# A change to a kernel

A Trainium2 kernel in raw Bass. Each change is traced through the code before it is run; then its result is given, and at the end why.

## The inputs

The reference program's inputs, by name, type and shape:

~~~text
x: float32 [6250, 128]
src: int32 [106250]
dst: int32 [106250]
edge_attr_20: float32 [106250, 20]
edge_weight: float32 [106250]
L0_gnn_phi_w1: float32 [3, 256, 256]
L0_gnn_phi_b1: float32 [3, 256]
L0_gnn_phi_w2: float32 [3, 256, 128]
L0_gnn_phi_b2: float32 [3, 128]
L0_gnn_psi_w1: float32 [3, 128, 256]
L0_gnn_psi_b1: float32 [3, 256]
L0_gnn_psi_w2: float32 [3, 256, 128]
L0_gnn_psi_b2: float32 [3, 128]
L0_gnn_proj_w: float32 [128, 128]
L0_gnn_proj_b: float32 [128]
L1_gnn_W_in2f: float32 [128, 128]
L1_gnn_W_f1: float32 [20, 128]
L1_gnn_b_f1: float32 [128]
L1_gnn_W_f2: float32 [128, 128]
L1_gnn_b_f2: float32 [128]
L1_gnn_W_o1: float32 [128, 128]
L1_gnn_b_o1: float32 [128]
L1_gnn_W_o2: float32 [128, 128]
L1_gnn_b_o2: float32 [128]
~~~

## The kernel

This version passes the check below. Parts that the changes do not touch are left out, as marked.

~~~python
import numpy as np
import concourse.bass as bass
from concourse import mybir
from contextlib import ExitStack
F32 = mybir.dt.float32
BF16 = mybir.dt.bfloat16
I32 = mybir.dt.int32
ALU = mybir.AluOpType
ACT = mybir.ActivationFunctionType
P = 128
NODES, EDGES, D, H, RBF, LAYERS = 6250, 106250, 128, 256, 20, 3
TILES = 4
GROUP = TILES * P
UNROLL = 4
GROUPS = -(-EDGES // (GROUP * UNROLL)) * UNROLL
AHEAD = 4
TABLE = (GROUPS + AHEAD) * TILES
WIN = 42
WIN3 = 3 * WIN
CHUNK = 512
CHUNKS = -(-NODES // CHUNK)
NPAD = CHUNK * CHUNKS
CT = CHUNK // P
NB = -(-NODES // P)
# ... lines 25 to 28 left out
PER_CHUNK = STEPS // CHUNKS
# ... lines 30 to 39 left out
def build(nc, xT, xN, src, dst, rcut, fT, phi_w1, phi_b1, phi_w2, phi_b2, psi_w1, psi_b1, psi_w2,
          psi_b2, psi_b2_last, proj_w, proj_b, w_in2f, w_f1, b_f1, w_f2, b_f2, w_o1, b_o1, w_o2, b_o2, out):
    ctx = ExitStack()
    with ctx:
# ... lines 44 to 47 left out
        def sem(name):
            return ctx.enter_context(nc.semaphore(name))
# ... lines 50 to 53 left out
        rel_d = nc.dram_tensor("relative_targets", [GROUPS + AHEAD, GROUP], BF16, kind="Internal").ap()
        sorted_d = nc.dram_tensor("sorted_messages", [(SPARE + NB) * GROUP, ROW], F32, kind="Internal").ap()
        w1 = sb("w1", [P, LAYERS, 2 * H])
# ... lines 57 to 59 left out
        b1_bc = sb("b1_bc", [P, LAYERS, H])
# ... lines 61 to 74 left out
        bf2_row = sb("bf2_row", [P, D])
        bf2_3 = sb("bf2_3", [P, D], BF16)
        first_row = sb("first_row", [P, P])
        ones = sb("ones", [P, P])
        ones_b = sb("ones_b", [P, P], BF16)
        ident = sb("ident", [P, P])
# ... lines 81 to 83 left out
        dst_f = sb("dst_f", [P, TABLE])
        base_i = sb("base_i", [1, GROUPS + AHEAD], I32)
        outside = sb("outside", [P, 1])
        outside_i = sb("outside_i", [P, 1], I32)
        far_i = sb("far_i", [P, 3], I32)
        far_f = sb("far_f", [P, 4])
# ... lines 90 to 93 left out
        G = sb("G", [P, UNROLL, TILES * H])
# ... lines 95 to 98 left out
        M = sb("M", [P, 2, TILES * H])
        agg = sb("agg", [P, 3, NPAD])
        inv = sb("inv", [P, NPAD])
        hT = sb("hT", [P, NPAD])
# ... lines 103 to 108 left out
        rstd = sb("rstd", [P, CHUNKS * CT])
        x1 = inv[:, :].rearrange("p (t d) -> p t d", d=D)
        rel_w = inv[:, 0:REL_BLOCKS * P // 2].bitcast(BF16).rearrange("p (b e) -> p b e", e=P)
        node_i = inv[:, 3 * GROUP:3 * GROUP + 1].bitcast(I32)
        m_b = G[:, 0, 0:CHUNK]
        t_b = G[:, 0, CHUNK:2 * CHUNK]
        u_b = G[:, 1, :].rearrange("p (h n) -> p h n", h=2)
        r_b = G[:, 2, 0:CHUNK]
        xres = G[:, 2, CHUNK:2 * CHUNK]
        h_b = G[:, 3, 0:CHUNK]
# ... lines 119 to 126 stand in the diff
        y_b = x_b
        far_B = G[:, 0, 0:H]
        far_A3 = G[:, 1, 0:3 * H // 2].bitcast(BF16).rearrange("p (c f) -> p c f", c=3)
        far_hf3 = G[:, 1, 0:3 * D // 2].bitcast(BF16).rearrange("p (c f) -> p c f", c=3)
        far_hot = G[:, 2, 0:CHUNK]
        far_iota = G[:, 3, 0:CHUNK]
        far_m = M[:, 0, 0:H]
        far_hf = M[:, 0, 0:D]
        zone = agg[:, 1:3, :].rearrange("p a n -> p (a n)")
        taken = [0]
        def part(n, dt=F32):
            at = taken[0]
# ... lines 139 to 172 left out
        PX = ps("PX", [P, 4, 512])
        PO = ps("PO", [P, 2, 512])
        PT = ps("PT", [P, 2, 512])
        tab_bank = [PO, PT]
        s_w = sem("weights_in")
        s_tab = sem("edge_tables_in")
        s_pool0 = sem("pool_constants")
        s_c = sem("vector_constants")
        s_bb = sem("bases_spread")
        s_bf2 = sem("bias_split_step")
        s_os = sem("outside_step")
        s_osum = sem("outside_summed")
        s_far_dst = sem("far_dst_in")
        s_far_idx = sem("far_indices")
# ... lines 187 to 209 left out
        s_zero = sem("agg_zeroed")
        s_z = sem("z_ready")
        s_t = sem("vector_step")
        s_m = sem("mean_ready")
# ... lines 214 to 220 stand in the diff
        s_prc = sem("projection_copied")
# ... lines 222 to 229 stand in the diff
        s_y = sem("y_ready")
        s_var = sem("variances_ready")
# ... lines 232 to 277 left out
        s_o2 = sem("o2_ready")
        s_oy = sem("residual_added")
# ... lines 280 to 286 stand in the diff
            return eng.value_load(outside_i[0:1, 0:1], min_val=0, max_val=P * TABLE) > 0
        chunk = lambda k: bass.ds(k * CHUNK, CHUNK)
        @block.sync
# ... lines 290 to 300 stand in the diff
                (pw[:, :], proj_w), (pb_col[:, :], proj_b),
                (win2f[:, :], w_in2f), (wf1[:, :], w_f1), (wf2[:, :], w_f2),
                (wo1[:, :], w_o1), (wo2[:, :], w_o2), (bf1_col[:, :], b_f1), (bo1_col[:, :], b_o1),
                (bo2_bc[:, :], b_o2.to_broadcast([P, D])),
                (c2_bc[:, :], psi_b2_last.to_broadcast([P, D])),
# ... lines 306 to 309 left out
            assert len(loads) == N_W
            for to, of in loads:
                sp.dma_start(to, of).then_inc(s_w, 16)
            sp.wait_ge(s_pool0, 1)
            sp.dma_start(bf2_row[0:3, :], b_f2.to_broadcast([3, D])).then_inc(s_w, 16)
            def store_tables(n, k):
                for half in range(2):
                    q = (n * CHUNKS + k) * 2 + half
                    r = k * CT + 2 * half
                    sp.wait_ge(s_bev, q + 1)
                    sp.dma_start(B_d[n][bass.ds(r * P, 2 * P), :].rearrange("(t p) f -> p t f", p=P),
                                 Bst[:, half, :, :]).then_inc(s_store[half], 16)
# ... lines 322 to 327 left out
            def stored(eng, n):
                for half in range(2):
                    eng.wait_ge(s_store[half], (n + 1) * CHUNKS * 32)
            def load_window(l, g, u):
# ... lines 332 to 336 left out
                sp.dma_start(A3[:, u, 0:width], table[bass.ds(b * 3, WIN3), :]).then_inc(s_win[u], 16)
            def load_rel(g, u):
                sp.dma_start(rel[:, u, :], rel_d[bass.ds(g, 1), :].to_broadcast([WIN3, GROUP])).then_inc(s_rel[u], 16)
            with nc.allow_non_contiguous_dma(reason="rows of a table"):
                sp.wait_ge(s_relw, 2)
                by_tile = rel_d.rearrange("g (j e) -> (g j) e", e=P)
                full = TABLE - REL_REST
                sp.dma_start(by_tile[0:full, :].rearrange("(b p) e -> p b e", p=P),
                             rel_w[:, 0:full // P, :]).then_inc(s_relst, 16)
                sp.dma_start(by_tile[full:TABLE, :], rel_w[0:REL_REST, full // P, :]).then_inc(s_relst, 16)
                sp.wait_ge(s_relst, 32)
                for c in range(2):
# ... lines 349 to 355 stand in the diff
                        load_window(l, u, u)
                        load_rel(u + 2, (u + 2) % UNROLL)
# ... lines 358 to 361 left out
                    with sp.If(any_outside(sp)):
                        sp.wait_ge(s_acc, (l + 1) * GROUPS)
                        with sp.Fori(1, EDGE_TILES + 1, 1) as t:
                            sp.wait_ge(s_far_idx, l * EDGE_TILES + t)
                            sp.dma_start(far_i[:, 0:1], dst[:, bass.ds(t - 1, 1)]).then_inc(s_far_dst, 16)
# ... lines 367 to 428 left out
        def _(pool):
            pool.memset(bf2_row[:, :], 0.0).then_inc(s_pool0, 1)
            pool.memset(first_row[:, :], 0.0).then_inc(s_pool0, 1)
            pool.memset(ident[:, :], 0.0).then_inc(s_pool0, 1)
            pool.memset(ones[:, :], 1.0).then_inc(s_pool0, 1)
# ... lines 434 to 443 left out
            pool.affine_select(out=below[:, :], in_=below[:, :], compare_op=ALU.is_ge, fill=0.0,
                               base=-1, pattern=[[1, P]], channel_multiplier=-1).then_inc(s_pool0, 1)
            pool.affine_select(out=not_below[:, :], in_=not_below[:, :], compare_op=ALU.is_ge, fill=0.0,
                               base=0, pattern=[[-1, P]], channel_multiplier=1).then_inc(s_pool0, 1)
# ... lines 448 to 462 stand in the diff
                    c = l * GROUPS + i * UNROLL + u
                    if u % 2 == 0:
                        pool.wait_ge(s_idx, l * (GROUPS // 2) + i * 2 + u // 2 + (1 if l < LAYERS else 3))
                    if l < LAYERS and not (isinstance(c, int) and c < UNROLL):
# ... lines 467 to 470 left out
                    for j in range(TILES):
                        at = bass.IndirectOffsetOnAxis(ap=idx[:, u * TILES + j:u * TILES + j + 1], axis=0)
                        if l < LAYERS:
                            pool.indirect_dma_start(
                                out=G[:, u, j * H:(j + 1) * H], out_offset=None, in_=B_d[l][:, :], in_offset=at).then_inc(s_G[u], 16)
# ... lines 476 to 482 stand in the diff
                    pool.wait_ge(s_store[half], (l + 1) * CHUNKS * 32)
                rows_in_out(l, 0)
                with pool.Fori(1, GROUPS // UNROLL, 1) as i:
                    rows_in_out(l, i)
                with pool.If(any_outside(pool)):
                    pool.wait_ge(s_acc, (l + 1) * GROUPS)
                    pool.iota(far_iota, pattern=[[1, CHUNK]], base=0, channel_multiplier=0,
                              allow_small_or_imprecise_dtypes=True).then_inc(s_far_iota, 1)
                    with pool.Fori(0, EDGE_TILES, 1) as t:
                        pool.wait_ge(s_far_idx, l * EDGE_TILES + t + 2)
# ... lines 493 to 514 left out
            def mask_prefixes(k, first=False):
                for n in range(PER_CHUNK):
                    at = k * PER_CHUNK + n
# ... lines 518 to 520 left out
                    pool.tensor_tensor(out=picked[:, n % 2, :, :], in0=one_bucket[:, n % 4, :, :],
                                       in1=prefix[:, n % 2, :].unsqueeze(1).to_broadcast([P, STEP, NB]),
                                       op=ALU.mult).then_inc(s_mul, 1)
                pool.wait_ge(s_hs, 3 * k + 3)
                pool.tensor_tensor(out=H3st[:, :, 2, :], in0=xres_t, in1=H3st[:, :, 1, :],
                                   op=ALU.subtract).then_inc(s_hlo, 1)
# ... lines 527 to 530 left out
            with pool.If(any_outside(pool)):
                pool.wait_ge(s_xres, 32 * CHUNKS)
                with pool.Fori(0, EDGE_TILES, 1) as t:
                    pool.wait_ge(s_far_idx, LAYERS * EDGE_TILES + t + 2)
# ... lines 535 to 541 left out
            with pool.Fori(1, GROUPS // UNROLL, 1) as i:
                rows_in_out(LAYERS, i)
# ... lines 544 to 558 stand in the diff
                act.activation(M[:, u % 2, :], M[:, u % 2, :], ACT.Relu).then_inc(s_M, 1)
            def node_step(l, k, first=False):
# ... lines 561 to 564 left out
                if l == 0:
                    act.wait_ge(s_pr, k + 1)
                    if not first:
                        act.wait_ge(s_h, k)
                    act.activation(xres, PX[:, 1, :], ACT.Copy).then_inc(s_prc, 1)
# ... lines 570 to 589 stand in the diff
                with act.Fori(1, GROUPS // UNROLL, 1) as i:
                    for u in range(UNROLL):
                        edge_step(l, i * UNROLL + u, u)
                node_step(l, 0, first=True)
                with act.Fori(1, CHUNKS, 1) as k:
                    node_step(l, k)
# ... lines 596 to 607 stand in the diff
                for n in range(PER_CHUNK):
                    at = k * PER_CHUNK + n
                    act.wait_ge(s_pre, at + 1)
                    if not (first and n < 2):
                        act.wait_ge(s_mul, at - 1)
                    act.activation(prefix[:, n % 2, :], PX[:, 3, 0:NB], ACT.Copy).then_inc(s_ps, 1)
                    to = act.value_load(zero_list[0:1, bass.ds(at, 1)], min_val=0, max_val=SPARE + NB - 1)
                    act.dma_start(sorted_d[bass.ds(to * GROUP, GROUP), :].rearrange("(t p) w -> p t w", p=P),
                                  zero_rows.unsqueeze(1).to_broadcast([P, TILES, ROW])).then_inc(s_clear, 16)
# ... lines 617 to 671 left out
            act.wait_ge(s_var, 2)
# ... lines 673 to 705 stand in the diff
                pe.wait_ge(s_hot, c + 1)
                if not (isinstance(c, int) and c < 2):
                    pe.wait_ge(s_acc, c - 1)
                for h in range(2):
                    for j in range(TILES):
                        mm = pe.matmul(PO[:, s, h * WIN:(h + 1) * WIN], M[:, s, j * H + h * P:j * H + (h + 1) * P],
                                       hot[:, u4, j, :], start=(j == 0), stop=(j == TILES - 1))
                if l == 0:
                    for j in range(TILES):
                        mm = pe.matmul(PO[:, s, 2 * WIN:3 * WIN], ones_b[:, :],
                                       hot[:, u4, j, :].bitcast(BF16)[:, 1::2],
                                       start=(j == 0), stop=(j == TILES - 1))
                mm.then_inc(s_seg, 1)
            def edge_step(l, i, u, first=False):
# ... lines 720 to 724 left out
                for j in range(TILES):
                    mm = pe.matmul(PX[:, 2 * (u % 2) + j // 2, (j % 2) * H:(j % 2 + 1) * H],
# ... lines 727 to 730 left out
            def edge_sums(l, k):
                for h in range(2):
                    mm = pe.matmul(PX[:, 0, :], w2[:, l, h, :], agg[:, h, chunk(k)], start=h == 0, stop=h == 1)
                mm.then_inc(s_z, 1)
            def node_step(l, k, first=False, last=False):
# ... lines 736 to 739 left out
                for h in range(2):
                    mm = pe.matmul(PX[:, 1 + h, :], v1[:, l, h * P:(h + 1) * P], m_b, start=True, stop=True)
                mm.then_inc(s_u, 1)
# ... lines 743 to 745 left out
                if l == 0:
                    pe.matmul(PX[:, 1, :], pw[:, :], hT[:, chunk(k)], start=True, stop=True).then_inc(s_pr, 1)
                if l < LAYERS - 1 and not first:
                    tables(l + 1, k - 1)
                if l < LAYERS - 1:
                    for h in range(2):
                        mm = pe.matmul(PX[:, 3, :], v2[:, l, h, :], u_b[:, h, :], start=h == 0, stop=h == 1)
                else:
                    if not first:
                        pe.wait_ge(s_y, k)
                    for t in range(CT):
                        for h in range(2):
# ... lines 758 to 768 stand in the diff
                for u in range(UNROLL):
# ... lines 770 to 775 left out
                with pe.If(any_outside(pe)):
                    sums = 3 if l == 0 else 2
                    with pe.Fori(0, EDGE_TILES, 1) as t:
                        with pe.Fori(0, CHUNKS, 1) as k:
                            n = (l * EDGE_TILES + t) * CHUNKS + k
                            pe.wait_ge(s_far_hot, n + 1)
                            for h in range(2):
                                mm = pe.matmul(PX[:, h, :], far_m[:, h * P:(h + 1) * P], far_hot,
                                               start=True, stop=True)
                            if l == 0:
                                mm = pe.matmul(PX[:, 2, :], ones[:, :], far_hot, start=True, stop=True)
                            mm.then_inc(s_far_seg, 1)
# ... lines 788 to 813 left out
            def sort_step(n, s):
                pe.wait_ge(s_ob, n + 1)
                for t in range(STEP):
                    mm = pe.matmul(PX[:, 3, 0:NB], below[:, :], one_bucket[:, s, t, :],
# ... lines 818 to 820 left out
                for t in range(STEP):
                    mm = pe.matmul(PX[:, 3, 0:NB], not_below[:, :], one_bucket[:, s, t, :],
                                   start=False, stop=True, skip_group_check=True)
                mm.then_inc(s_cum, 1)
            with pe.Fori(0, CHUNKS, 1) as k:
                pe.wait_ge(s_x1, k + 1)
                for t in range(CT):
                    mm = pe.transpose(PX[:, 0, t * P:(t + 1) * P], x_b[:, t * D:(t + 1) * D], ident[:, :])
                mm.then_inc(s_x1p, 1)
                for n in range(PER_CHUNK):
                    if n == 2:
                        pe.wait_ge(s_x1T, k + 1)
                        for t in range(CT):
                            mm = pe.matmul(PX[:, 1, t * D:(t + 1) * D], m_b[:, t * P:(t + 1) * P], win2f[:, :],
# ... lines 835 to 837 left out
            def filter_step(i, u):
# ... lines 839 to 849 left out
                for j in range(TILES):
                    mm = pe.matmul(PO[:, u % 2, j * D:(j + 1) * D], hotT[:, u % 2, j * P:(j + 1) * P],
# ... lines 852 to 857 left out
                for j in range(TILES):
                    mm = pe.matmul(PX[:, 2 + u % 2, j * D:(j + 1) * D], sp_b[:, u % 2, j * P:(j + 1) * P],
# ... lines 860 to 870 left out
            def sum_sorted(i, u):
# ... lines 872 to 875 left out
                for j in range(TILES):
                    mm = pe.matmul(PX[:, u % 3, 0:P], sorted_rows[:, u, j, 0:D], hot128[:, u % 2, j, :],
# ... lines 878 to 885 left out
            def out_hidden(k):
                pe.matmul(PX[:, 0, :], wo1[:, :], agg[:, 0, chunk(k)], start=True, stop=True).then_inc(s_o1, 1)
            def out_product(k, first=False):
# ... lines 889 to 891 left out
                for t in range(CT):
                    mm = pe.matmul(PX[:, 3, t * D:(t + 1) * D], sp_b[:, 0, t * P:(t + 1) * P], wo2[:, :],
                                   start=True, stop=True)
                mm.then_inc(s_o2, 1)
# ... lines 896 to 904 left out
                out_product(k)
# ... lines 906 to 917 stand in the diff
                ins.then_inc(s_bf2, 1)
                dve.wait_ge(s_bf2, bf2_steps[0])
# ... lines 920 to 970 stand in the diff
                    dve.tensor_copy(far_i[:, 2:3], src_t[:, bass.ds(t, 1)])
                dve.tensor_scalar(far_i[:, 1:2], far_i[:, 0:1], 0, None, ALU.max)
            def far_edges(l):
                with dve.If(any_outside(dve)):
                    dve.wait_ge(s_acc, (l + 1) * GROUPS)
                    dve.wait_ge(s_far_iota, l + 1)
                    with dve.Fori(0, EDGE_TILES, 1) as t:
# ... lines 978 to 981 left out
                        dve.tensor_scalar(far_f[:, 1:2], dst_f[:, bass.ds(t, 1)], 0.0, None,
                                          ALU.is_lt).then_inc(s_far_step, 1)
                        dve.wait_ge(s_far_step, step + 1)
                        dve.scalar_tensor_tensor(out=far_f[:, 2:3], in0=dst_f[:, bass.ds(t, 1)],
                                                 scalar=float(WIN), in1=far_f[:, 1:2],
                                                 op0=ALU.is_ge, op1=ALU.add).then_inc(s_far_step, 1)
# ... lines 988 to 1003 left out
                        with dve.Fori(0, CHUNKS, 1) as k:
# ... lines 1005 to 1010 left out
                            for h in range(3 if l == 0 else 2):
                                part_sum = agg[:, h, bass.ds(k * CHUNK, CHUNK)]
                                last = dve.tensor_tensor(out=part_sum, in0=part_sum, in1=PX[:, h, :], op=ALU.add)
                            last.then_inc(s_far_acc, 1)
                            dve.wait_ge(s_far_acc, m + 1)
            def far_filter_rows():
                def tile(t):
                    far_indices(LAYERS * EDGE_TILES + t, t, by_source=False)
                    dve.tensor_copy(far_f[:, 0:1], far_i[:, 0:1]).then_inc(s_far_idx, 1)
                    dve.wait_ge(s_far_rows[LAYERS], 16 * (t + 1))
                    if not (isinstance(t, int) and t < 1):
# ... lines 1022 to 1027 left out
                    dve.wait_ge(s_far_hf, t + 1)
                with dve.If(any_outside(dve)):
# ... lines 1030 to 1052 stand in the diff
                if not (isinstance(c, int) and c < 2):
                    dve.wait_ge(s_X, c - 1)
                dve.tensor_scalar(hotT[:, u % 2, :], rel[:, u % UNROLL, :], node_of[0:WIN3, :], None,
                                  ALU.is_equal).then_inc(s_hotT, 1)
            def build_hot(c, g, u4):
                if not (isinstance(c, int) and c < UNROLL):
                    dve.wait_ge(s_seg, c - UNROLL + 1)
                dve.tensor_tensor(out=hot[:, u4, :, :],
                                  in0=iota1[:, :].unsqueeze(1).to_broadcast([P, TILES, WIN]),
                                  in1=dst_f[:, bass.ds(g * TILES, TILES)].unsqueeze(2).to_broadcast([P, TILES, WIN]),
# ... lines 1063 to 1092 left out
            def statistics(k, n):
                for t in range(CT):
                    last = dve.bn_stats(st4[:, t, :], y_b[:, t * D:(t + 1) * D])
# ... lines 1096 to 1125 left out
            def normalise(k, tiles):
                for t in range(tiles):
                    row = inv[:, bass.ds((k * CT + t) * D, D)]
                    last = dve.tensor_scalar(row, row, mean[:, bass.ds(k * CT + t, 1)],
                                             rstd[:, bass.ds(k * CT + t, 1)], ALU.subtract, ALU.mult)
                return last
            def means(l, k):
                kk = l * CHUNKS + k
                dve.wait_ge(s_z, kk + 1)
                dve.scalar_tensor_tensor(out=t_b, in0=agg[:, 2, chunk(k)], scalar=b2_col[:, l:l + 1],
                                         in1=PX[:, 0, :], op0=ALU.mult, op1=ALU.add).then_inc(s_t, 1)
                dve.wait_ge(s_t, 1 + kk + 1)
                dve.tensor_tensor(out=m_b, in0=t_b, in1=inv[:, chunk(k)], op=ALU.mult).then_inc(s_m, 1)
            def node_step(l, k, first=False, last=False):
                kk = l * CHUNKS + k
                if not last:
                    if l == 0:
                        dve.wait_ge(s_inv, k + 2)
# ... lines 1144 to 1150 stand in the diff
                    if l == 0:
                        if not first:
                            dve.wait_ge(s_keep, k)
                        dve.wait_ge(s_prc, k + 1)
                        dve.scalar_tensor_tensor(out=h_b, in0=xres, scalar=pb_col[:, 0:1],
                                                 in1=r_b, op0=ALU.add, op1=ALU.add).then_inc(s_h, 1)
                    else:
                        dve.wait_ge(s_keep, CHUNKS)
                        dve.tensor_tensor(out=h_b, in0=hT[:, chunk(k)], in1=r_b, op=ALU.add).then_inc(s_h, 1)
                    if l == 0 and not (isinstance(k, int) and k >= CHUNKS - 2):
                        dve.reciprocal(inv[:, bass.ds((k + 2) * CHUNK, CHUNK)],
                                       inv[:, bass.ds((k + 2) * CHUNK, CHUNK)]).then_inc(s_inv, 1)
                else:
# ... lines 1164 to 1166 left out
                    dve.tensor_tensor(out=by_node(r_b), in0=by_node(PX[:, 3, :]),
                                      in1=c2_bc[:, :].unsqueeze(1).to_broadcast([P, CT, D]),
                                      op=ALU.add).then_inc(s_r, 1)
                    dve.wait_ge(s_r, kk + 1)
# ... lines 1171 to 1184 stand in the diff
                    edge_step(l, 0, u, behind=u >= 2)
                with dve.Fori(1, GROUPS // UNROLL, 1) as i:
# ... lines 1187 to 1191 left out
                if l == 0:
                    dve.wait_ge(s_acc, GROUPS)
                    dve.tensor_scalar(inv[:, :], agg[:, 2, :], 1.0, None, ALU.max).then_inc(s_t, 1)
                    dve.wait_ge(s_t, 1)
                if l == 0:
                    for k in range(2):
                        dve.reciprocal(inv[:, chunk(k)], inv[:, chunk(k)]).then_inc(s_inv, 1)
# ... lines 1199 to 1201 left out
                with dve.Fori(1, CHUNKS - 2, 1) as k:
                    node_step(l, k)
# ... lines 1204 to 1210 stand in the diff
                normalise(k, CT).then_inc(s_nx, 1)
                dve.wait_ge(s_nx, k + 1)
                dve.tensor_copy(x_b, inv[:, chunk(k)]).then_inc(s_x1, 1)
# ... lines 1214 to 1217 left out
            def remainder(k):
                dve.wait_ge(s_hs, 3 * k + 1)
                dve.tensor_tensor(out=xres_t, in0=hf, in1=H3st[:, :, 0, :], op=ALU.subtract).then_inc(s_hs, 1)
# ... lines 1221 to 1247 left out
            for b in range(NB):
                dve.tensor_scalar(same_b, bucket_b, float(b), 0.0, ALU.is_equal, ALU.add,
                                  accum_out=many[:, b:b + 1]).then_inc(s_cnt, 1)
# ... lines 1251 to 1261 left out
            after(dve.tensor_tensor(out=starts, in0=summed, in1=groups_b, op=ALU.subtract))
            after(dve.tensor_scalar(starts, starts, float(GROUP), None, ALU.mult))
# ... lines 1264 to 1270 stand in the diff
            after(dve.scalar_tensor_tensor(out=head, in0=head, scalar=float(SPARE), in1=iota_b[:, :],
                                           op0=ALU.add, op1=ALU.add))
# ... lines 1273 to 1277 left out
            dve.tensor_scalar(M[0:NB, 0, 0:SORTED], iota_t[0:NB, :], col_end[0:NB, :], None,
                              ALU.is_ge).then_inc(s_mask, 1)
# ... lines 1280 to 1304 left out
            def steps_of_chunk(k, first=False, last=False):
                for n in range(PER_CHUNK):
                    at = k * PER_CHUNK + n
# ... lines 1308 to 1452 left out
~~~

## The check

Each version is built for the chip and then run in the instruction-level simulator with its race detector on. The run must end, and the outputs must be finite and agree with the reference within bounds. A version can fail by a data race, a semaphore race, a deadlock, NaN or inf, wrong values, a read of memory that it has not written, or a refusal by the build. The simulator fills memory that was never written with NaN and refuses most reads of bytes that still belong to an earlier tile.

## Change 1, to the kernel above

~~~diff
--- before.py
+++ after.py
@@ -119,8 +119,7 @@
         x_b = G[:, 3, CHUNK:2 * CHUNK]
         xres_t = xres.rearrange("p (t d) -> p t d", d=D)
         Bst = M[:, :, 0:2 * H].rearrange("p s (t f) -> p s t f", t=2)
-        Af = M[:, 0, 2 * H:4 * H].rearrange("p (t f) -> p t f", t=2)
-        Ar = M[:, 1, 2 * H:4 * H].rearrange("p (t f) -> p t f", t=2)
+        Ar = M[:, :, 2 * H:4 * H].rearrange("p s (t f) -> p s t f", t=2)
         A3st = sb("A3st", [P, 2, 2, 3, H], BF16)
         H3st = A3st[:, 0, :, :, :].rearrange("p t c f -> p (t c f)").rearrange(
             "p (t c f) -> p t c f", t=CT, c=3)
@@ -214,7 +213,6 @@
         s_u = sem("u_ready")
         s_ur = sem("u_relu")
         s_v = sem("v_ready")
-        s_x0 = sem("x_chunk_copied")
         s_r = sem("psi_relu_ready")
         s_inv = sem("inverse_counts")
         s_pr = sem("residual_projected")
@@ -222,8 +220,12 @@
         s_h = sem("h_ready")
         s_tp = sem("table_product")
         s_bev = sem("B_rows_copied")
-        s_at = sem("A_split_step")
-        s_am = sem("A_two_parts")
+        s_at = sem("A_first_part")
+        s_ar = sem("A_remainder")
+        s_am = sem("A_second_part")
+        s_first = sem("first_weights_in")
+        s_xT = sem("x_columns_in")
+        s_w1 = sem("phi_weights_ready")
         s_lo = sem("A_third_part")
         s_store = [sem(f"table_stored{i}") for i in range(2)]
         s_xres = sem("x_rows_in")
@@ -280,7 +282,8 @@
         s_y2 = sem("y2_ready")
         s_norm = sem("rows_normed")
         s_out = sem("rows_out")
-        N_W = 24
+        N_W = 23
+        EARLY = 2 * CHUNK
         block = ctx.enter_context(nc.Block())
         def any_outside(eng):
             eng.wait_ge(s_os, 6)
@@ -290,11 +293,15 @@
         def _(sp):
             sp.dma_start(src_t[:, :], src).then_inc(s_tab, 16)
             sp.dma_start(G[:, 0, 0:TABLE].bitcast(I32), dst).then_inc(s_tab, 16)
-            sp.dma_start(hT[:, :], xT).then_inc(s_tab, 16)
+            sp.dma_start(w1[:, 0, 0:H], phi_w1[0, 0:P, :]).then_inc(s_first, 16)
+            sp.dma_start(w1[:, 0, H:2 * H], phi_w1[0, P:2 * P, :]).then_inc(s_first, 16)
+            sp.dma_start(hT[:, 0:EARLY], xT[:, 0:EARLY]).then_inc(s_first, 16)
+            sp.dma_start(b1_bc[:, :, :], phi_b1.rearrange("(a l) f -> a l f", a=1).to_broadcast(
+                [P, LAYERS, H])).then_inc(s_first, 16)
+            sp.dma_start(hT[:, EARLY:NPAD], xT[:, EARLY:NPAD]).then_inc(s_xT, 16)
             loads = [
-                (w1[:, :, 0:H], phi_w1[:, 0:P, :].rearrange("l p f -> p l f")),
-                (w1[:, :, H:2 * H], phi_w1[:, P:2 * P, :].rearrange("l p f -> p l f")),
-                (b1_bc[:, :, :], phi_b1.rearrange("(a l) f -> a l f", a=1).to_broadcast([P, LAYERS, H])),
+                (w1[:, 1:LAYERS, 0:H], phi_w1[1:LAYERS, 0:P, :].rearrange("l p f -> p l f")),
+                (w1[:, 1:LAYERS, H:2 * H], phi_w1[1:LAYERS, P:2 * P, :].rearrange("l p f -> p l f")),
                 (v1[:, :, :], psi_w1.rearrange("l p f -> p l f")),
                 (b2_col[:, :], phi_b2), (c2_col[:, :], psi_b2),
                 (c1_col[:, :, :], psi_b1),
@@ -349,7 +356,7 @@
                     load_rel(c, c)
                 with sp.Fori(0, CHUNKS, 1) as k:
                     store_tables(0, k)
-                sp.wait_ge(s_c, 6)
+                sp.wait_ge(s_c, 5)
                 for l in range(LAYERS):
                     stored(sp, l)
                     for u in range(UNROLL):
@@ -448,15 +455,18 @@
             pool.affine_select(out=ident[:, :], in_=ident[:, :], compare_op=ALU.not_equal, fill=1.0,
                                base=0, pattern=[[-1, P]], channel_multiplier=1).then_inc(s_pool0, 1)
             pool.memset(first_row[0:1, :], 1.0).then_inc(s_pool0, 1)
-            pool.memset(agg[:, :, :], 0.0).then_inc(s_zero, 1)
             last_row = pool.alloc_register("last_row")
             row_before = pool.alloc_register("row_before")
             pool.reg_mov(row_before, NPAD - 2)
+            agg_flat = agg[:, :, :].rearrange("p a n -> p (a n)")
+            piece = 3 * NPAD // (2 * CHUNKS)
             def third_part(n, k):
                 for half in range(2):
                     q = (n * CHUNKS + k) * 2 + half
+                    if n == 0:
+                        pool.memset(agg_flat[:, q * piece:(q + 1) * piece], 0.0).then_inc(s_zero, 1)
                     pool.wait_ge(s_am, q + 1)
-                    pool.tensor_tensor(out=A3st[:, half, :, 2, :], in0=Ar, in1=A3st[:, half, :, 1, :],
+                    pool.tensor_tensor(out=A3st[:, half, :, 2, :], in0=Ar[:, half, :, :], in1=A3st[:, half, :, 1, :],
                                        op=ALU.subtract).then_inc(s_lo, 1)
             def rows_in_out(l, i):
                 for u in range(UNROLL):
@@ -476,7 +486,7 @@
                         else:
                             pool.indirect_dma_start(
                                 out=sorted_d[:, :], out_offset=at, in_=rows[:, u, j, :], in_offset=None).then_inc(s_G[u], 16)
-            with pool.Fori(0, CHUNKS, 1) as k:
+            for k in range(CHUNKS):
                 third_part(0, k)
             for l in range(LAYERS):
                 for half in range(2):
@@ -544,15 +554,17 @@
         @block.scalar
         def _(act):
             act.preload_act_table_set("natural_log_exp_and_others")
-            act.wait_ge(s_w, 16 * (N_W + 1))
-            act.wait_ge(s_c, 6)
-            def copy_B(n, k):
+            def two_parts(n, k):
                 for half in range(2):
                     q = (n * CHUNKS + k) * 2 + half
-                    act.wait_ge(s_at, 3 * q + 1)
+                    act.wait_ge(s_tp, q + 1)
                     if not (isinstance(q, int) and q < 2):
                         act.wait_ge(s_store[half], (n * CHUNKS + k) * 32)
-                    act.activation(Bst[:, half, :, :], tab_bank[half][:, :, H:2 * H], ACT.Copy).then_inc(s_bev, 1)
+                    act.activation(A3st[:, half, :, 0, :], tab_bank[half][:, :, 0:H], ACT.Copy).then_inc(s_at, 1)
+                for half in range(2):
+                    q = (n * CHUNKS + k) * 2 + half
+                    act.wait_ge(s_ar, q + 1)
+                    act.activation(A3st[:, half, :, 1, :], Ar[:, half, :, :], ACT.Copy).then_inc(s_am, 1)
             def edge_step(l, g, u):
                 c = l * GROUPS + g
                 act.wait_ge(s_add, c + 1)
@@ -570,20 +582,13 @@
                 if l < LAYERS - 1 and not first:
                     if l == 0:
                         keep(k - 1)
-                    copy_B(l + 1, k - 1)
+                    two_parts(l + 1, k - 1)
             def keep(k):
                 act.wait_ge(s_h, k + 1)
                 act.activation(hT[:, chunk(k)], h_b, ACT.Copy).then_inc(s_keep, 1)
-            act.wait_ge(s_tab, 48)
-            act.activation(h_b, hT[:, 0:CHUNK], ACT.Copy).then_inc(s_x0, 1)
-            act.wait_ge(s_tp, 2)
-            act.activation(h_b, hT[:, CHUNK:2 * CHUNK], ACT.Copy).then_inc(s_x0, 1)
-            copy_B(0, 0)
-            with act.Fori(1, CHUNKS - 1, 1) as k:
-                act.wait_ge(s_tp, 2 * k + 2)
-                act.activation(h_b, hT[:, bass.ds((k + 1) * CHUNK, CHUNK)], ACT.Copy).then_inc(s_x0, 1)
-                copy_B(0, k)
-            copy_B(0, CHUNKS - 1)
+            for k in range(CHUNKS):
+                two_parts(0, k)
+            act.wait_ge(s_w, 16 * (N_W + 1))
             for l in range(LAYERS):
                 for u in range(UNROLL):
                     edge_step(l, u, u)
@@ -596,12 +601,12 @@
                 if l == 0:
                     keep(CHUNKS - 1)
                 if l < LAYERS - 1:
-                    copy_B(l + 1, CHUNKS - 1)
+                    two_parts(l + 1, CHUNKS - 1)
             act.wait_ge(s_var, 1)
             act.activation(std[:, :], veps[:, :], ACT.Sqrt).then_inc(s_std, 1)
             act.preload_act_table_set("natural_log_exp_and_others")
             act.wait_ge(s_list, 1)
-            act.wait_ge(s_zero, 3 + (2 * LAYERS - 1) * CHUNKS)
+            act.wait_ge(s_zero, 2 + (2 * LAYERS + 1) * CHUNKS)
             def copies_of_chunk(k, first=False):
                 act.wait_ge(s_x1p, k + 1)
                 act.activation(m_b, PX[:, 0, :], ACT.Copy).then_inc(s_x1T, 1)
@@ -673,33 +678,27 @@
             act.activation(std[:, :], veps[:, :], ACT.Sqrt).then_inc(s_std, 1)
         @block.tensor
         def _(pe):
-            pe.wait_ge(s_w, 16 * (N_W + 1))
             pe.wait_ge(s_pool0, 14)
-            pe.wait_ge(s_c, 3)
-            last = pe.matmul(PX[:, 0, 0:GROUPS + AHEAD], first_row[:, :], dst_f[:, 0:TABLE:TILES],
-                             start=True, stop=True).then_inc(s_bb, 1)
-            pe.wait_ge(s_c, 6)
+            pe.wait_ge(s_c, 1)
+            pe.matmul(PX[:, 0, 0:GROUPS + AHEAD], first_row[:, :], dst_f[:, 0:TABLE:TILES],
+                      start=True, stop=True).then_inc(s_bb, 1)
+            pe.wait_ge(s_c, 5)
             for b in range(REL_BLOCKS):
                 wide = min(P, TABLE - b * P)
                 last = pe.transpose(PX[0:wide, 2 + b // 4, b % 4 * P:(b % 4 + 1) * P], dst_f[:, b * P:b * P + wide],
                                     ident[:, :])
             last.then_inc(s_relT, 1)
-            pe.wait_ge(s_os, 5)
-            pe.matmul(PX[:, 1, 0:1], ones[:, :], outside[:, :], start=True, stop=True).then_inc(s_osum, 1)
             def tables(n, k):
-                if n == 0:
-                    pe.wait_ge(s_x0, k + 1)
-                else:
+                if n > 0:
                     pe.wait_ge(s_h, (n - 1) * CHUNKS + k + 1)
                 for half in range(2):
                     q = (n * CHUNKS + k) * 2 + half
                     if not (isinstance(q, int) and q < 2):
                         pe.wait_ge(s_bev, q - 1)
-                        pe.wait_ge(s_am, q - 1)
-                    for t in range(2):
-                        mm = pe.matmul(tab_bank[half][:, t, :],
-                                       h_b[:, (2 * half + t) * P:(2 * half + t + 1) * P],
-                                       w1[:, n, :], start=True, stop=True)
+                        pe.wait_ge(s_ar, q - 1)
+                    for t in range(2 * half, 2 * half + 2):
+                        nodes = hT[:, (k * CT + t) * P:(k * CT + t + 1) * P] if n == 0 else h_b[:, t * P:(t + 1) * P]
+                        mm = pe.matmul(tab_bank[half][:, t % 2, :], nodes, w1[:, n, :], start=True, stop=True)
                     mm.then_inc(s_tp, 1)
             def sum_messages(l, c, s, u4):
                 pe.wait_ge(s_M, c + 1)
@@ -758,11 +757,17 @@
                             mm = pe.matmul(PX[:, 3, t * D:(t + 1) * D], u_b[:, h, t * P:(t + 1) * P],
                                            v2[:, l, h, :], start=h == 0, stop=h == 1)
                 mm.then_inc(s_v, 1)
-            pe.wait_ge(s_c, 6)
+            pe.wait_ge(s_first, 64)
+            pe.wait_ge(s_w1, 1)
+            for k in range(CHUNKS):
+                if k * CHUNK == EARLY:
+                    pe.wait_ge(s_xT, 16)
+                tables(0, k)
+            pe.wait_ge(s_os, 5)
+            pe.matmul(PX[:, 1, 0:1], ones[:, :], outside[:, :], start=True, stop=True).then_inc(s_osum, 1)
             pe.wait_ge(s_os, 6)
-            tables(0, 0)
-            with pe.Fori(1, CHUNKS, 1) as k:
-                tables(0, k)
+            pe.wait_ge(s_w, 16 * (N_W + 1))
+            pe.wait_ge(s_w1, 2)
             pe.wait_ge(s_bev, 2 * CHUNKS)
             pe.wait_ge(s_am, 2 * CHUNKS)
             for l in range(LAYERS):
@@ -906,12 +911,9 @@
             out_product(CHUNKS - 1)
         @block.vector
         def _(dve):
-            dve.wait_ge(s_w, 16 * (N_W + 1))
-            dve.wait_ge(s_tab, 48)
+            dve.wait_ge(s_tab, 32)
             dve.wait_ge(s_pool0, 14)
             dve.tensor_copy(dst_f[:, :], G[:, 0, 0:TABLE].bitcast(I32)).then_inc(s_c, 1)
-            dve.tensor_tensor(out=w1[:, :, 0:H], in0=w1[:, :, 0:H], in1=w1[:, :, H:2 * H],
-                              op=ALU.subtract).then_inc(s_c, 1)
             bf2_steps = [0]
             def after_bf2(ins):
                 bf2_steps[0] += 1
@@ -920,51 +922,57 @@
             dve.tensor_copy(ones_b[:, :], ones[:, :])
             dve.tensor_scalar(node_i, node_of[:, :], float(43691), None, ALU.mult).then_inc(s_c, 1)
             dve.tensor_copy(idx[:, :], src_t[:, 0:UNROLL * TILES]).then_inc(s_idx, 2)
-            dve.wait_ge(s_c, 3)
+            dve.wait_ge(s_c, 2)
             after_bf2(dve.tensor_scalar(node_i, node_i, 17, None, ALU.arith_shift_right))
             after_bf2(dve.tensor_copy(node_of[:, :], node_i))
-            parts, left = (M[:, 0, 0:2 * D].bitcast(BF16).rearrange("p (c d) -> p c d", c=4)[:, c, :]
-                           for c in range(2)), M[:, 1, 0:D]
-            high, mid = parts
-            chosen = M[:, 1, D:2 * D]
-            after_bf2(dve.tensor_copy(high, bf2_row[:, :]))
-            after_bf2(dve.tensor_tensor(out=left, in0=bf2_row[:, :], in1=high, op=ALU.subtract))
-            after_bf2(dve.tensor_copy(mid, left))
-            after_bf2(dve.tensor_tensor(out=left, in0=left, in1=mid, op=ALU.subtract))
-            after_bf2(dve.tensor_scalar(chosen, high, ident[:, 0:1], None, ALU.mult))
-            after_bf2(dve.scalar_tensor_tensor(out=chosen, in0=mid, scalar=ident[:, 1:2], in1=chosen,
-                                               op0=ALU.mult, op1=ALU.add))
-            after_bf2(dve.scalar_tensor_tensor(out=bf2_3[:, :], in0=left, scalar=ident[:, 2:3], in1=chosen,
-                                               op0=ALU.mult, op1=ALU.add))
             dve.wait_ge(s_bb, 1)
             bases = PX[:, 0, 0:GROUPS + AHEAD]
             dve.tensor_copy(base_i[:, :], bases[0:1, :]).then_inc(s_c, 1)
             dve.tensor_copy(G[:, 1, 0:GROUPS + AHEAD], bases).then_inc(s_c, 1)
-            dve.wait_ge(s_c, 5)
-            by_tile = dst_f[:, :].rearrange("p (g j) -> p g j", j=TILES)
-            real, below0, out_f = M[:, 0, 0:TABLE], M[:, 1, 0:TABLE], G[:, 2, 0:TABLE]
+            real, below0, out_f = (inv[:, at:at + TABLE] for at in (2 * TABLE, 3 * TABLE, 4 * TABLE))
             dve.tensor_scalar(real, dst_f[:, :], 0.0, None, ALU.is_ge).then_inc(s_os, 1)
             dve.wait_ge(s_os, 1)
+            dve.wait_ge(s_c, 4)
+            by_tile = dst_f[:, :].rearrange("p (g j) -> p g j", j=TILES)
             dve.tensor_tensor(out=by_tile, in0=by_tile,
                               in1=G[:, 1, 0:GROUPS + AHEAD].unsqueeze(2).to_broadcast([P, GROUPS + AHEAD, TILES]),
                               op=ALU.subtract).then_inc(s_c, 1)
-            dve.wait_ge(s_c, 6)
-            dve.tensor_scalar(below0, dst_f[:, :], 0.0, None, ALU.is_lt).then_inc(s_os, 1)
-            dve.wait_ge(s_os, 2)
-            dve.scalar_tensor_tensor(out=out_f, in0=dst_f[:, :], scalar=float(WIN), in1=below0,
-                                     op0=ALU.is_ge, op1=ALU.add).then_inc(s_os, 1)
-            dve.wait_ge(s_os, 3)
-            dve.tensor_tensor(out=out_f, in0=out_f, in1=real, op=ALU.mult).then_inc(s_os, 1)
-            dve.wait_ge(s_os, 4)
-            dve.tensor_scalar(real, out_f, 1.0, 0.0, ALU.mult, ALU.add, accum_out=outside[:, :]).then_inc(s_os, 1)
+            dve.wait_ge(s_first, 64)
+            dve.tensor_tensor(out=w1[:, 0, 0:H], in0=w1[:, 0, 0:H], in1=w1[:, 0, H:2 * H],
+                              op=ALU.subtract).then_inc(s_w1, 1)
             dve.wait_ge(s_relT, 1)
             blocks = PX[:, 2:4, :].rearrange("p b (t e) -> p (b t) e", e=P)
             dve.tensor_copy(rel_w[:, 0:REL_BLOCKS - 1, :], blocks[:, 0:REL_BLOCKS - 1, :]).then_inc(s_relw, 1)
             dve.tensor_copy(rel_w[0:REL_REST, REL_BLOCKS - 1, :],
                             blocks[0:REL_REST, REL_BLOCKS - 1, :]).then_inc(s_relw, 1)
-            dve.wait_ge(s_osum, 1)
-            dve.tensor_copy(outside_i[:, :], PX[:, 1, 0:1]).then_inc(s_os, 1)
-            dve.tensor_copy(far_f[:, 0:1], outside[:, :]).then_inc(s_far_idx, 1)
+            def outside_windows():
+                dve.wait_ge(s_c, 5)
+                dve.tensor_scalar(below0, dst_f[:, :], 0.0, None, ALU.is_lt).then_inc(s_os, 1)
+                dve.wait_ge(s_os, 2)
+                dve.scalar_tensor_tensor(out=out_f, in0=dst_f[:, :], scalar=float(WIN), in1=below0,
+                                         op0=ALU.is_ge, op1=ALU.add).then_inc(s_os, 1)
+                dve.wait_ge(s_os, 3)
+                dve.tensor_tensor(out=out_f, in0=out_f, in1=real, op=ALU.mult).then_inc(s_os, 1)
+                dve.wait_ge(s_os, 4)
+                dve.tensor_scalar(real, out_f, 1.0, 0.0, ALU.mult, ALU.add,
+                                  accum_out=outside[:, :]).then_inc(s_os, 1)
+                dve.wait_ge(s_osum, 1)
+                dve.tensor_copy(outside_i[:, :], PX[:, 1, 0:1]).then_inc(s_os, 1)
+                dve.tensor_copy(far_f[:, 0:1], outside[:, :]).then_inc(s_far_idx, 1)
+            def bias_parts():
+                at = 5 * TABLE
+                parts = inv[:, at:at + D].bitcast(BF16).rearrange("p (c d) -> p c d", c=2)
+                left, chosen = inv[:, at + D:at + 2 * D], inv[:, at + 2 * D:at + 3 * D]
+                high, mid = parts[:, 0, :], parts[:, 1, :]
+                after_bf2(dve.tensor_copy(high, bf2_row[:, :]))
+                after_bf2(dve.tensor_tensor(out=left, in0=bf2_row[:, :], in1=high, op=ALU.subtract))
+                after_bf2(dve.tensor_copy(mid, left))
+                after_bf2(dve.tensor_tensor(out=left, in0=left, in1=mid, op=ALU.subtract))
+                after_bf2(dve.tensor_scalar(chosen, high, ident[:, 0:1], None, ALU.mult))
+                after_bf2(dve.scalar_tensor_tensor(out=chosen, in0=mid, scalar=ident[:, 1:2], in1=chosen,
+                                                   op0=ALU.mult, op1=ALU.add))
+                after_bf2(dve.scalar_tensor_tensor(out=bf2_3[:, :], in0=left, scalar=ident[:, 2:3], in1=chosen,
+                                                   op0=ALU.mult, op1=ALU.add))
             def far_indices(n, t, by_source=True):
                 dve.wait_ge(s_far_dst, 16 * (n + 1))
                 if by_source:
@@ -1030,23 +1038,20 @@
                     tile(0)
                     with dve.Fori(1, EDGE_TILES, 1) as t:
                         tile(t)
-            def split_A(n, k):
+            def split_tables(n, k):
                 for half in range(2):
                     tt = n * CHUNKS + k
                     q = tt * 2 + half
                     dve.wait_ge(s_tp, q + 1)
-                    dve.tensor_tensor(out=Af, in0=tab_bank[half][:, :, 0:H],
-                                      in1=b1_bc[:, n:n + 1, :].to_broadcast([P, 2, H]), op=ALU.add).then_inc(s_at, 1)
                     if not (isinstance(q, int) and q < 2):
                         dve.wait_ge(s_store[half], tt * 32)
-                    dve.wait_ge(s_at, q * 3 + 1)
-                    dve.tensor_copy(A3st[:, half, :, 0, :], Af).then_inc(s_at, 1)
-                    dve.wait_ge(s_at, q * 3 + 2)
-                    if not (isinstance(q, int) and q < 1):
-                        dve.wait_ge(s_lo, q)
-                    dve.tensor_tensor(out=Ar, in0=Af, in1=A3st[:, half, :, 0, :], op=ALU.subtract).then_inc(s_at, 1)
-                    dve.wait_ge(s_at, q * 3 + 3)
-                    dve.tensor_copy(A3st[:, half, :, 1, :], Ar).then_inc(s_am, 1)
+                    dve.tensor_tensor(out=Bst[:, half, :, :], in0=tab_bank[half][:, :, H:2 * H],
+                                      in1=b1_bc[:, n:n + 1, :].to_broadcast([P, 2, H]), op=ALU.add).then_inc(s_bev, 1)
+                    dve.wait_ge(s_at, q + 1)
+                    if not (isinstance(q, int) and q < 2):
+                        dve.wait_ge(s_lo, q - 1)
+                    dve.tensor_tensor(out=Ar[:, half, :, :], in0=tab_bank[half][:, :, 0:H],
+                                      in1=A3st[:, half, :, 0, :], op=ALU.subtract).then_inc(s_ar, 1)
             def build_hotT(l, i, u):
                 c = l * GROUPS + i * UNROLL + u
                 dve.wait_ge(s_rel[u % UNROLL], (l * (GROUPS // UNROLL) + i + u // UNROLL + 1) * 16)
@@ -1144,7 +1149,7 @@
                     means(l, k + 1)
                 if l < LAYERS - 1:
                     if not first:
-                        split_A(l + 1, k - 1)
+                        split_tables(l + 1, k - 1)
                     dve.wait_ge(s_v, kk + 1)
                     dve.tensor_scalar(r_b, PX[:, 3, :], c2_col[:, l:l + 1], 0.0, ALU.add, ALU.max).then_inc(s_r, 1)
                     dve.wait_ge(s_r, kk + 1)
@@ -1171,14 +1176,18 @@
                     dve.tensor_tensor(out=y_b, in0=r_b, in1=xres, op=ALU.add).then_inc(s_y, 1)
                     dve.wait_ge(s_y, k + 1)
                     statistics(k, k)
-            split_A(0, 0)
-            with dve.Fori(1, CHUNKS, 1) as k:
-                split_A(0, k)
+            for k in range(CHUNKS):
+                split_tables(0, k)
+            outside_windows()
+            dve.wait_ge(s_w, 16 * (N_W + 1))
+            dve.tensor_tensor(out=w1[:, 1:LAYERS, 0:H], in0=w1[:, 1:LAYERS, 0:H], in1=w1[:, 1:LAYERS, H:2 * H],
+                              op=ALU.subtract).then_inc(s_w1, 1)
+            bias_parts()
             for u in range(2):
                 build_hotT(0, 0, u)
                 build_hot(u, u, u)
             for l in range(LAYERS):
-                dve.wait_ge(s_zero, 1 + 2 * l * CHUNKS)
+                dve.wait_ge(s_zero, 2 * (l + 1) * CHUNKS)
                 for half in range(2):
                     dve.wait_ge(s_store[half], (l + 1) * CHUNKS * 32)
                 for u in range(UNROLL):
@@ -1204,7 +1213,7 @@
                 node_step(l, CHUNKS - 2)
                 node_step(l, CHUNKS - 1, last=True)
                 if l < LAYERS - 1:
-                    split_A(l + 1, CHUNKS - 1)
+                    split_tables(l + 1, CHUNKS - 1)
             inverse_std(0)
             hf = PX[:, 1, :].rearrange("p (t d) -> p t d", d=D)
             def x1_rows(k):
@@ -1264,7 +1273,7 @@
             dve.tensor_scalar(full, groups_b, 1.0, None, ALU.min).then_inc(s_start, 1)
             dve.wait_ge(s_start, 1)
             head = zero_list_f[:, 0:NB]
-            dve.wait_ge(s_zero, 3 + (2 * LAYERS - 1) * CHUNKS)
+            dve.wait_ge(s_zero, 2 + (2 * LAYERS + 1) * CHUNKS)
             after(dve.scalar_tensor_tensor(out=head, in0=summed, scalar=-float(SPARE + 1), in1=iota_b[:, :],
                                            op0=ALU.add, op1=ALU.subtract))
             after(dve.tensor_tensor(out=head, in0=head, in1=full, op=ALU.mult))
~~~

### Trace

1. Hunks in order.
- `Af` is dropped. `Ar` becomes a per-half view of `M[:, :, 2*H:4*H]`.
- `s_x0` is dropped. `s_ar`, `s_first`, `s_xT` and `s_w1` are new, and `s_at` and `s_am` change meaning.
- `N_W` becomes 23 and `EARLY` is 1024.
- SP splits the loads of `w1` and `hT`, moves that of `b1_bc`, and its `s_c` wait becomes 5.
- Pool zeroes `agg` in pieces, counts them on `s_zero`, and reads `Ar[:, half]`.
- ACT replaces `copy_B` with `two_parts`, which reads columns 0:H of `PO`/`PT`.
- PE reads `hT` directly for layer 0, waits on `s_ar`, and does the `s_osum` matmul after the tables.
- DVE renumbers `s_c`, moves scratch to `inv`, delays the outside and bias work, and replaces `split_A` with `split_tables`, which reads both column ranges of `PO`/`PT`.
- The `s_zero` thresholds change.

2. Sizes. GROUPS = 52*4 = 208, TABLE = 212*4 = 848, CHUNKS = 13 and NPAD = 6656. The list loses `b1_bc` only and both `w1` entries stay, so 24 becomes 23, and `assert len(loads) == N_W` agrees. With `bf2_row` the full count is 16*24, which is `16 * (N_W + 1)`.

3. Early loads. Four DMAs increment `s_first`, and both waits are for the full 64. The semaphore counts engines, and only the complete total proves that all data landed; 64 is that total. Chunks 0 and 1 read `hT` columns 0..1023. At k=2, `k * CHUNK == EARLY` holds and PE waits `s_xT` 16. Chunk 12 ends at 6656. DVE subtracts within `w1[:, 0]` after `s_first` 64, and PE waits `s_w1` 1. Layers 1 and 2 are subtracted after `s_w`, and PE waits `s_w1` 2. These regions are disjoint from the layer 0 weights being read.

4. `s_c`. The increments are now 1 `dst_f`, 2 `node_i`, 3 `base_i`, 4 `G[:, 1]`, 5 relative `dst_f`. PE waits 1 before the `first_row` matmul and 5 before the transposes. DVE waits 2 before the shift, 4 before the subtraction and 5 in `outside_windows`. The in-place write follows `s_bb` for PE's read and `s_os` 1 for the read by `real`. No printed wait still asks for 6.

5. Does scratch in `inv` overlap anything? `REL_BLOCKS` is defined out of sight; 848 columns in blocks of 128 make seven, so `rel_w` takes words 0..447. `node_i` is word 1536. `real` is 1696..2543, `below0` 2544..3391, `out_f` 3392..4239, and the bias pieces end at 4240+384 = 4624. All are disjoint and lie inside 6656. The SP stores into `rel_d` read only `rel_w`. The bias chain waits after each step through `after_bf2`, and `bf2_row` is covered by the `s_w` wait above `bias_parts()`.

6. Zeroing. `piece` = 19968//26 = 768. At q=25 the slice ends at 19968, exactly the whole of `agg`. There are 26 increments instead of 1, so every later threshold must rise by 25. Layer 0 goes 1 to 26, layer 1 goes 27 to 52, layer 2 goes 53 to 78, and the final wait goes 68 to 93. All four differ by 25.

7. Is SBUF reuse in the table pipeline ordered? For q=0 and 1 the slots are fresh. At q=2, ACT waits `s_store[0]` >= 32 before overwriting `A3st[:, 0, :, 0, :]`, and DVE waits the same before `Bst`. DVE waits `s_lo` >= 1 before `Ar[:, 0]`; Pool's q=0 subtraction gives that, and Pool had itself waited `s_am` 1, so ACT's read has also ended. At q=25 the wait is `s_lo` >= 24, which is q=23, the same half. `Bst` and `Ar` use columns 0:512 and 512:1024 of `M`, which are disjoint.

8. Does PE overwrite PSUM too early? Before q=2 it waits `s_bev` >= 1 and `s_ar` >= 1. The second follows DVE's `s_at` wait, so ACT's read is covered. At q=25 both are 24. That is ordered.

9. Can the three engines wait on each other? For q=0 and 1, PE gives `s_tp`, ACT gives `s_at`, DVE gives `s_bev` then `s_ar`, ACT then gives `s_am`, and Pool gives `s_lo`. ACT's first loop does not depend on `s_ar`, and DVE never waits on `s_am`. `s_relw` comes before `split_tables`, so SP reaches its stores. In node steps DVE's `split_tables(l + 1, k - 1)` meets ACT's `two_parts(l + 1, k - 1)` and PE's `tables(l + 1, k - 1)`. `outside_windows` waits `s_osum`, which PE issues after all layer 0 tables, and DVE has drained those already. No cycle appears.

10. Are the ACT and DVE reads of one PSUM tile ordered with each other? ACT does `act.wait_ge(s_tp, q + 1)`, then reads `tab_bank[half][:, :, 0:H]`. DVE does `dve.wait_ge(s_tp, q + 1)`, then reads `tab_bank[half][:, :, H:2 * H]`. The tile is `[P, 2, 512]` fp32, so each `t` is one 2 KiB bank. Columns 0..255 and 256..511 are the two halves of that same bank, on all four quadrants. Both instructions walk t=0 and then t=1.

11. What closes it? At q=0 the only condition either has is `s_tp` >= 1. DVE waits `s_at` only after its `Bst` read has been issued, and ACT waits `s_ar` only in its second loop. At q=2 both also need `s_store[0]` >= 32, which is again a common release. At q=25 the two pairs are `s_tp` 26 and `s_store[1]` >= 384 on each side. No edge joins the `s_at` producer to the `s_bev` producer. Before the change, `act.wait_ge(s_at, 3 * q + 1)` held ACT's copy until DVE had finished its only read of the bank. That wait has gone, with nothing in its place.

12. Does it matter when both only read? The Trainium skill's PSUM page says that two engines on one bank and quadrant at once raise a collision, with ScalarE read against VectorE read and disjoint columns included, and that readers can get wrong data. The second DVE read, for `Ar`, follows `s_at`, so it does not collide with ACT's read of that q. Overlap is likely, since each read covers 512 elements per partition after the same semaphore. On the very first trip DVE may still be copying `rel_w`, but later trips release both together.

13. Remaining operands. ACT writes BF16 into SBUF from PSUM. DVE takes one PSUM input plus one SBUF input, both times. Pool touches SBUF only. All are legal.

14. Weighing. Counts, SBUF slots and progress all close. The one open place is the unordered ACT and DVE access to the same banks of `PO` and `PT` in `two_parts` and `split_tables`. The forecast is a PSUM bank conflict in the layer 0 tables. The remaining doubt is whether the detector counts a pair of reads.

Verdict before the run: it fails with a data race (chance of passing: 36 in 100).

### Result

The version failed with a data race.

~~~text
PsumBankConflict: PSUM bank conflict (core 0): Activation READ(PO) and the earlier DVE READ(PO) both use PSUM bank 4, partitions 0-31, and nothing orders them: the earlier instruction is DVE instruction #14 and engine Activation is only synchronized with DVE instructions through #11.
Prior Instruction I-4938 : DVE TensorTensor wait:S[table_product]>=1 out=[dt.float32@M_set:[[2048, 128], [1, 512]]] in=[dt.float32@PO_set+256:[[1024, 128], [512, 2], [1, 256]], dt.float32@b1_bc_set:[[768, 128], [0, 2], [1, 256]]] op=AluOpType.add  update:S[B_rows_copied]++1
Current Instruction I-2305 : ACT Activation wait:S[table_product]>=1 out=[dt.bfloat16@A3st_set:[[3072, 128], [768, 2], [1, 256]]] in=[dt.float32@PO_set:[[1024, 128], [512, 2], [1, 256]], 0, 1, 0] func=ActivationFunctionType.Copy  update:S[A_first_part]++1
~~~

## Trying a fix

Steps 10 to 12 found this fault: ACT I-2305 and DVE I-4938 both wait only `table_product` >= 1, then read `PO` in bank 4. A repair must order the DVE `Bst` read after ACT's `s_at`; moving the existing wait covers both halves, `PO` and `PT`, in every layer.

~~~diff
--- before.py
+++ after.py
@@ -1044,9 +1044,9 @@
                     q = tt * 2 + half
                     dve.wait_ge(s_tp, q + 1)
+                    dve.wait_ge(s_at, q + 1)
                     if not (isinstance(q, int) and q < 2):
                         dve.wait_ge(s_store[half], tt * 32)
                     dve.tensor_tensor(out=Bst[:, half, :, :], in0=tab_bank[half][:, :, H:2 * H],
                                       in1=b1_bc[:, n:n + 1, :].to_broadcast([P, 2, H]), op=ALU.add).then_inc(s_bev, 1)
-                    dve.wait_ge(s_at, q + 1)
                     if not (isinstance(q, int) and q < 2):
                         dve.wait_ge(s_lo, q - 1)
~~~

ACT's only PSUM read of each q now completes before either DVE read. The next ACT read of that half needs PE's matmuls, which wait `s_bev` and `s_ar`. No count changes. ACT reaches `s_at` without this q's `s_bev` or `s_ar`, needing only earlier stores, so no cycle arises. The remaining risk is a second fault, hidden so far, in the new order of setup or in left-out lines. Chance of passing: 85 in 100.

The patched version passed the check.

The run confirms that the moved `dve.wait_ge(s_at, q + 1)` closes the reported conflict in the simulator; the patched version was not run on a chip. It cures the fault and gives up the overlap of ACT's copy with the `Bst` read of the same q. The forecast's "needing only earlier stores" is false: ACT also waits for `s_tp`, and for earlier `s_ar` counts in its second loop. Neither needs this q's DVE reads, so no cycle follows. The forecast's "must" is also too strong: making ACT's copy wait for this q's `s_bev` would order the same two reads the other way round.

## Why change 1 failed

The rule is in the message and in the Trainium skill's PSUM page: two engines on one bank and quadrant at once collide, two reads at disjoint columns included. In the passing kernel, `act.wait_ge(s_at, 3 * q + 1)` held ACT's `copy_B` until DVE's one PSUM read, the `Af` add, had completed. A chip would be harmed whenever the reads overlap: by the page, status 1004 and wrong data in the readers. The chip was not run.

The trace in hindsight. Steps 10 and 11 decided it, and both hold. The counts recomputed (23 loads, 848 columns, 93 on `s_zero`, `s_store[1]` 384) hold. Step 5 took seven blocks with `REL_BLOCKS` out of sight, and the multiples of 32 in step 7 rest partly on a left-out second store. In step 9, "ACT's first loop does not depend on `s_ar`" is true only of the counts of the same k: from q = 2 on, the `s_tp` that it waits for follows PE's wait on an earlier `s_ar`, and ACT's own second loop of the k before also waits on `s_ar`. Those counts come from earlier trips, so no cycle arises. The result settles the doubt of step 14: the detector counts a pair of reads. The patched version keeps the load, `s_zero` and reuse waits and passes, which supports steps 3 to 9 in the simulator.

To carry over. When a change gives two engines separate column ranges of one PSUM tile, map the ranges to 2 KiB banks and 32-partition quadrants. Where they share both, check that some wait orders the two engines, even if both only read; the same holds for any two tensors in one bank and quadrant. A wait removed along with a renamed semaphore may have been that order.
